# A change to a kernel

A Trainium2 kernel in raw Bass. Each change is traced through the code before it is run; then its result is given, and at the end why.

## The inputs

The reference program's inputs, by name, type and shape:

~~~text
x: float32 [6250, 256]
src: int32 [106250]
dst: int32 [106250]
edge_attr_64: float32 [106250, 64]
L0_gnn_W: float32 [256, 256]
L0_gnn_A: float32 [1, 576]
L1_gnn_W_in: float32 [256, 256]
L1_gnn_b_in: float32 [256]
L1_gnn_W_agg: float32 [3, 256, 256]
L1_gnn_W_self: float32 [3, 256, 256]
L1_gnn_b_hid: float32 [3, 256]
L1_gnn_W_out: float32 [256, 256]
L1_gnn_b_out: float32 [256]
L2_gnn_W_f: float32 [128, 256]
L2_gnn_W_b: float32 [128, 256]
L2_gnn_bias_param: float32 [256]
L3_gnn_W: float32 [256, 256]
~~~

## The kernel

This version passes the check below. Parts that the changes do not touch are left out, as marked.

~~~python
import concourse.bass as bass
from concourse import mybir
from contextlib import ExitStack
FP32 = mybir.dt.float32
I32 = mybir.dt.int32
BF16 = mybir.dt.bfloat16
ALU = mybir.AluOpType
ACT = mybir.ActivationFunctionType
AX = mybir.AxisListType
P = 128
N_NODES = 6250
N_EDGES = 106250
F = 256
E_DIM = 64
NT = -(-N_NODES // P)
NPAD = NT * P
LAST = N_NODES - (NT - 1) * P
J = 8
GE = P * J
NG = -(-N_EDGES // GE)
# ... lines 21 to 24 left out
BIG = 2.0 ** 126
# ... lines 26 to 29 left out
ALPHA = 0.2
def copy(eng, out, in_):
    return eng.tensor_scalar(out, in_, 1.0, None, ALU.mult)
# ... lines 33 to 36 left out
class Chain:
    def __init__(self, eng, sem, base=0):
        self.eng, self.sem, self.base, self.n = eng, sem, base, 0
    def __call__(self, ins):
        self.n += 1
        ins.then_inc(self.sem, 1)
        self.eng.wait_ge(self.sem, self.base + self.n)
class Kernel:
# ... lines 45 to 47 left out
        sb, dram = self.sb, self.dram
# ... lines 49 to 55 left out
        self.bounds = sb("bounds", [1, 2, 2, NG], I32)
        self.ident = sb("ident", [P, P], FP32)
        self.ones = sb("ones", [P, P], FP32)
        self.before = sb("before", [P, P], FP32)
        self.col = sb("col", [P, P], FP32)
        self.node_id = sb("node_id", [P, NT], FP32)
        self.tile_no = sb("tile_no", [P, NT], FP32)
        self.neg_base = sb("neg_base", [P, NT], FP32)
    def sb(self, name, shape, dt):
        return self.ctx.enter_context(self.nc.sbuf_tensor(name, shape, dt))
    def ps(self, name, shape, dt):
        return self.ctx.enter_context(self.nc.psum_tensor(name, shape, dt))
    def sem(self, scope, name):
        if scope not in self.scopes:
            self.scopes[scope] = handles = []
            scope.callback(self.nc.all_engine_barrier)
            scope.callback(self.nc.clear_and_free_semaphores, handles)
        self.scopes[scope].append(self.nc.alloc_semaphore(name))
        return self.scopes[scope][-1]
    def dram(self, name, shape, dt):
        return self.nc.dram_tensor(name, shape, dt, kind="Internal").ap()
    def constants(self):
        nc = self.nc
        with ExitStack() as c:
# ... lines 80 to 88 left out
            def _(pool):
                pool.memset(self.ident[:, :], 0.0).then_inc(filled, 1)
# ... lines 91 to 102 left out
            def _(dve):
                dve.wait_ge(ids_made, 3)
                dve.tensor_copy(self.col[:, :], iot[:, :]).then_inc(cast, 1)
                dve.tensor_copy(self.neg_base[:, :], iob[:, :]).then_inc(cast, 1)
# ... lines 107 to 109 left out
    def edges(self):
# ... lines 111 to 116 left out
        rec, place, logit_e = self.rec, self.place, self.logit_e
        with ExitStack() as c:
            def sb(name, shape, dt):
                return c.enter_context(nc.sbuf_tensor(name, shape, dt))
            def sem(name):
                return self.sem(c, name)
# ... lines 123 to 141 left out
            attr_free, steps, tile_steps, attr_steps = sem("attr_free"), sem("steps"), sem("tile_steps"), sem("attr_steps")
# ... lines 143 to 145 left out
            def _(sp):
# ... lines 147 to 157 left out
                sp.dma_start(self.rec_by_dst.rearrange("(g p j) c -> p g (j c)", p=P, j=J),
                             rec[:, :, :, :].rearrange("p g j c -> p g (j c)")).then_inc(stored, 16)
                sp.wait_ge(loaded, 16 * n_loads)
                sp.dma_start(self.key_row.rearrange("(g p j) -> p g j", p=P, j=J), ids[:, 1, :, :]).then_inc(stored, 16)
                with sp.Fori(0, (NG - 2) // 2) as i:
                    for q in range(2):
                        sp.wait_ge(attr_free, i * 2 + (q + 1))
                        sp.dma_start(at[:, q, :, :].rearrange("p j d -> p (j d)"),
                                     attr_full[bass.ds(i * 2 + q, 1), :, :].rearrange("g p x -> (g p) x")
# ... lines 167 to 179 left out
            def _(dve):
                dve.memset(ids[:, :, NG - 1, :], PAD_NODE).then_inc(padded, 1)
                dve.sem_inc(attr_free, 2)
                dve.wait_ge(loaded, 16 * n_loads)
                for w in range(2):
                    dve.tensor_copy(rec[:, :, :, w], ids[:, w, :, :]).then_inc(packed, 1)
                step = Chain(dve, steps)
# ... lines 187 to 191 left out
                with dve.Fori(0, NT) as b:
                    dve.tensor_scalar(is_b[:, :], tile_f[:, :], self.tile_no[:, bass.ds(b, 1)], 0.0,
                                      ALU.is_equal, ALU.add, accum_out=counts[:, bass.ds(b, 1)]).then_inc(tile_steps, 1)
# ... lines 195 to 197 left out
                step(dve.tensor_tensor_scan(upto[:, :], ones_s[:, 0:NT], total[:, :], 0.0, ALU.mult, ALU.add))
                step(dve.tensor_tensor(start[:, :], upto[:, :], total[:, :], ALU.subtract))
                step(dve.tensor_tensor(start[:, :], start[:, :], pc[:, 0, 0:NT], ALU.add))
                step(dve.tensor_scalar(start[:, :], start[:, :], 1.0, None, ALU.subtract))
                with dve.Fori(0, NT) as b:
                    tstep = Chain(dve, tile_steps, b * 4 + NT)
                    tile_no = self.tile_no[:, bass.ds(b, 1)]
                    tstep(dve.tensor_scalar(is_b[:, :], tile_f[:, :], tile_no, None, ALU.is_equal))
                    tstep(dve.tensor_tensor_scan(run[:, :], ones_s[:, :], is_b[:, :], start[:, bass.ds(b, 1)],
                                                 ALU.mult, ALU.add))
                    tstep(dve.tensor_tensor(here[:, :], is_b[:, :], run[:, :], ALU.mult))
                    tstep(dve.tensor_tensor(place_f[:, :], place_f[:, :], here[:, :], ALU.add))
                step(dve.tensor_copy(place[:, :], place_f[:, :]))
                dve.wait_ge(consts, 16)
                def logits(g, q, wait, base):
                    dve.wait_ge(attr_in[q], wait)
                    astep = Chain(dve, attr_steps, base)
                    astep(dve.tensor_tensor(prod[:, :, :], at[:, q, :, :],
                                            a_e[:, None, :].to_broadcast([P, J, E_DIM]), ALU.mult))
                    dve.sem_inc(attr_free, 1)
                    astep(dve.tensor_reduce(logit_e[:, bass.ds(g, 1), :].rearrange("p g j -> p (g j)"),
                                            prod[:, :, :], AX.X, ALU.add))
# ... lines 220 to 230 left out
    def ranges(self, order):
        nc = self.nc
        rec_dram = (self.rec_by_dst, self.rec_by_src)[order]
        with ExitStack() as c:
            def sb(name, shape, dt):
                return c.enter_context(nc.sbuf_tensor(f"{name}{order}", shape, dt))
            def sem(name):
                return self.sem(c, f"{name}{order}")
            rec = sb("rg_rec", [P, NG, J, 2], I32)
# ... lines 240 to 243 left out
            pT = c.enter_context(nc.psum_tensor(f"rg_pT{order}", [P, 2, P], FP32))
            pR = c.enter_context(nc.psum_tensor(f"rg_pR{order}", [1, 2, P], FP32))
            got, steps, turned, found = sem("rg_got"), sem("rg_steps"), sem("rg_turned"), sem("rg_found")
            block = c.enter_context(nc.Block())
            @block.sync
            def _(sp):
                sp.dma_start(rec[:, :, :, :].rearrange("p g j c -> p g (j c)"),
                             rec_dram.rearrange("(g p j) c -> p g (j c)", p=P, j=J)).then_inc(got, 16)
            @block.vector
            def _(dve):
                step = Chain(dve, steps)
                dve.wait_ge(got, 16)
                step(dve.tensor_copy(key[:, :, :], rec[:, :, :, 1 - order]))
                step(dve.tensor_reduce(ext[:, 0, :], key[:, :, :], AX.X, ALU.min))
                step(dve.tensor_reduce(ext[:, 1, :], key[:, :, :], AX.X, ALU.max))
                dve.wait_ge(turned, 1)
                step(dve.tensor_reduce(ext_t[:, 0:1], pT[0:NG, 0, :], AX.X, ALU.min))
                step(dve.tensor_reduce(ext_t[:, 1:2], pT[0:NG, 1, :], AX.X, ALU.max))
                step(dve.tensor_scalar(ext_t[:, 1:2], ext_t[:, 1:2], float(P), None, ALU.add))
                dve.wait_ge(turned, 2)
                step(dve.tensor_copy(ext_i[:, :, :], pR[:, :, 0:NG]))
                shift = P.bit_length() - 1
                dve.tensor_scalar(self.bounds[0:1, order, :, :], ext_i[:, :, :], shift, None,
# ... lines 267 to 269 left out
            def _(pe):
                pe.wait_ge(steps, 3)
                nc.tensor.transpose(pT[0:NG, 0, :], ext[:, 0, :], self.ident[:, :])
                nc.tensor.transpose(pT[0:NG, 1, :], ext[:, 1, :], self.ident[:, :]).then_inc(turned, 1)
                pe.wait_ge(steps, 6)
                nc.tensor.transpose(pR[:, 0, 0:NG], ext_t[:, 0:1], self.ident[0:NG, 0:NG])
                nc.tensor.transpose(pR[:, 1, 0:NG], ext_t[:, 1:2], self.ident[0:NG, 0:NG]).then_inc(turned, 1)
    def tiles_of_group(self, eng, order, g):
        return (eng.value_load(self.bounds[0:1, order, 0, bass.ds(g, 1)], min_val=0, max_val=NT - 1),
                eng.value_load(self.bounds[0:1, order, 1, bass.ds(g, 1)], min_val=1, max_val=NT))
    def aggregate(self, name, order, table, width, acc, at, zero, count=None):
# ... lines 281 to 283 left out
        R, GS = 4, 2
        SL, LAG = 4, 2
        tw = table.shape[1]
        with ExitStack() as c:
            def sb(nm, shape, dt):
                return c.enter_context(nc.sbuf_tensor(f"{name}_{nm}", shape, dt))
            def sem(nm):
                return self.sem(c, f"{name}_{nm}")
            rec = sb("rec", [P, R, J, 2], I32)
            rows = sb("rows", [P, GS, J, tw], BF16)
            krel = sb("krel", [P, J], FP32)
            hot = sb("hot", [P, SL * J, P], BF16)
            one = sb("one", [P, 1], BF16)
            sums = c.enter_context(nc.psum_tensor(f"{name}_sums", [P, SL * 512], FP32))
            if count is not None:
                members = c.enter_context(nc.psum_tensor(f"{name}_members", [P, SL * 512], FP32))
# ... lines 300 to 302 left out
            rec_free, rec_used = sem("rec_free"), sem("rec_used")
            pool_turns = sem("pool_turns")
            hot_ready, sums_ready, steps, zeroed, added = sem("hot_ready"), sem("sums_ready"), sem("steps"), sem("zeroed"), sem("added")
# ... lines 306 to 308 left out
            def _(sp):
                with sp.Fori(0, NG // R) as i:
                    for s in range(R):
                        sp.wait_ge(rec_free, i * R + (s + 1))
                        sp.wait_ge(rec_used, i * R + (s + 1))
                        sp.dma_start(rec[:, s, :, :].rearrange("p j c -> p (j c)"),
                                     recs[bass.ds(i * R + s, 1), :, :].rearrange("g p x -> (g p) x")).then_inc(rec_in[s], 16)
            @block.gpsimd
            def _(pool):
                with pool.Fori(0, NG // R) as i:
                    for s in range(R):
# ... lines 320 to 322 left out
                        pool.sem_inc(pool_turns, 1)
                        for j in range(J):
                            pool.indirect_dma_start(
                                out=rows[:, q, j, :], out_offset=None, in_=table,
                                in_offset=bass.IndirectOffsetOnAxis(ap=rec[:, s, j, order:order + 1], axis=0),
                            ).then_inc(rows_in[q][j], 16)
            @block.vector
            def _(dve):
                dve.memset(one[:, :], 1.0).then_inc(zeroed, 1)
                dve.memset(sums[:, (SL - LAG) * 512:SL * 512], 0.0).then_inc(zeroed, 1)
                if zero:
                    dve.memset(acc[:, :, at:at + width], 0.0).then_inc(zeroed, 1)
                if count is not None:
                    dve.memset(members[:, (SL - LAG) * 512:SL * 512], 0.0).then_inc(zeroed, 1)
                    dve.memset(count[:, :], 0.0).then_inc(zeroed, 1)
                dve.wait_ge(zeroed, n_zeroed)
                dve.sem_inc(rec_free, R)
                dve.sem_inc(added, LAG)
                dve.sem_inc(hot_ready, 1)
                npair = dve.alloc_register(f"{name}_dve_pairs")
                slot = dve.alloc_register(f"{name}_dve_slot")
                old_slot = dve.alloc_register(f"{name}_dve_old_slot")
                tiles = [dve.alloc_register(f"{name}_dve_tile{k}") for k in range(LAG)]
                dve.reg_mov(npair, 0)
                dve.reg_mov(slot, 0)
                dve.reg_mov(old_slot, SL - LAG)
                for r in tiles:
                    dve.reg_mov(r, 0)
                def add_old(n, sl, b):
                    cell = acc[:, bass.ds(b, 1), at:at + width].rearrange("p a w -> p (a w)")
                    dve.wait_ge(added, n + LAG)
                    if count is not None:
                        many = count[:, bass.ds(b, 1)]
                        dve.tensor_tensor(many, many, members[:, bass.ds(sl * 512, 1)], ALU.add).then_inc(steps, 1)
                    dve.tensor_tensor(cell, cell, sums[:, bass.ds(sl * 512, width)], ALU.add).then_inc(added, 1)
                K = 2 if count is not None else 1
                with dve.Fori(0, NG // R) as i:
                    for s in range(R):
                        dve.wait_ge(rec_in[s], i * 16 + 16)
                        lo, hi = self.tiles_of_group(dve, order, i * R + s)
                        with dve.Fori(lo, hi) as b:
                            n = dve.snap(npair)
                            sl = dve.snap(slot, min_val=0, max_val=SL - 1)
                            old = dve.snap(old_slot, min_val=0, max_val=SL - 1)
                            b_old = dve.snap(tiles[0], min_val=0, max_val=NT - 1)
                            dve.wait_ge(hot_ready, n + 1)
                            dve.tensor_scalar(krel[:, :], rec[:, s, :, 1 - order], self.neg_base[:, bass.ds(b, 1)],
                                              None, ALU.add).then_inc(steps, 1)
                            dve.wait_ge(steps, n * K + 1)
                            dve.tensor_tensor(hot[:, bass.ds(sl * J, J), :], self.col[:, None, :].to_broadcast([P, J, P]),
                                              krel[:, :, None].to_broadcast([P, J, P]), ALU.is_equal).then_inc(hot_ready, 1)
                            dve.wait_ge(sums_ready, n + 1)
                            add_old(n, old, b_old)
                            for r, newer in zip(tiles, tiles[1:]):
                                dve.reg_mov(r, newer)
                            dve.reg_mov(tiles[-1], b)
                            dve.reg_add(npair, npair, 1)
                            dve.reg_alu(slot, npair, SL - 1, ALU.bitwise_and)
                            dve.reg_add(old_slot, npair, SL - LAG)
                            dve.reg_alu(old_slot, old_slot, SL - 1, ALU.bitwise_and)
                        dve.sem_inc(rec_free, 1)
                for r in tiles:
                    n = dve.snap(npair)
                    old = dve.snap(old_slot, min_val=0, max_val=SL - 1)
                    b_old = dve.snap(r, min_val=0, max_val=NT - 1)
                    dve.wait_ge(sums_ready, n + 1)
                    if count is not None:
                        dve.sem_inc(steps, 1)
                    add_old(n, old, b_old)
                    dve.reg_add(npair, npair, 1)
                    dve.reg_add(old_slot, npair, SL - LAG)
                    dve.reg_alu(old_slot, old_slot, SL - 1, ALU.bitwise_and)
                n = dve.snap(npair)
                dve.wait_ge(added, n + LAG)
                if count is not None:
                    dve.wait_ge(steps, n * K)
                dve.sem_inc(rec_free, 1)
            @block.tensor
            def _(pe):
                pe.wait_ge(zeroed, n_zeroed)
                pe.sem_inc(rows_free, GS)
                pe.sem_inc(rec_used, R)
                pe.sem_inc(sums_ready, LAG)
                npair = pe.alloc_register(f"{name}_pe_pairs")
                slot = pe.alloc_register(f"{name}_pe_slot")
                pe.reg_mov(npair, 0)
                pe.reg_mov(slot, 0)
                with pe.Fori(0, NG // R) as i:
                    for s in range(R):
                        q = s % GS
                        lo, hi = self.tiles_of_group(pe, order, i * R + s)
                        with pe.Fori(lo, hi) as b:
                            n = pe.snap(npair)
                            sl = pe.snap(slot, min_val=0, max_val=SL - 1)
                            pe.wait_ge(added, n + 1)
                            pe.wait_ge(hot_ready, n + 2)
                            out = sums[:, bass.ds(sl * 512, width)]
                            for j in range(J):
                                pe.wait_ge(rows_in[q][j], (i * (R // GS) + (s // GS + 1)) * 16)
                                hot_j = hot[:, bass.ds(sl * J + j, 1), :].rearrange("p a n -> p (a n)")
                                for part in range(3):
                                    last = nc.tensor.matmul(out, hot_j, rows[:, q, j, part * width:(part + 1) * width],
                                                            start=(j == 0 and part == 0), stop=(j == J - 1 and part == 2))
                                if count is not None:
                                    last = nc.tensor.matmul(members[:, bass.ds(sl * 512, 1)], hot_j, one[:, :],
                                                            start=(j == 0), stop=(j == J - 1))
                            last.then_inc(sums_ready, 1)
                            pe.reg_add(npair, npair, 1)
                            pe.reg_alu(slot, npair, SL - 1, ALU.bitwise_and)
                        pe.wait_ge(sums_ready, pe.snap(npair) + LAG)
                        pe.sem_inc(rows_free, 1)
                        pe.sem_inc(rec_used, 1)
    def attention(self, acc, a_dst, degree):
        nc = self.nc
        table, rec_all, place, logit_e = self.tab_z, self.rec, self.place, self.logit_e
        recs = self.rec_by_dst.rearrange("(g p j) c -> g p (j c)", p=P, j=J)
        R, GS = 4, 2
        with ExitStack() as c:
            def sb(nm, shape, dt):
                return c.enter_context(nc.sbuf_tensor(f"at_{nm}", shape, dt))
            def ps(nm, shape):
                return c.enter_context(nc.psum_tensor(f"at_{nm}", shape, FP32))
            def sem(nm):
                return self.sem(c, f"at_{nm}")
            rec = sb("rec", [P, R, J, 2], I32)
            keys = sb("keys", [P, GS, GE], I32)
            rows = sb("rows", [P, GS, J, W0], FP32)
            moved = sb("moved", [P, GS, J, 2], I32)
# ... lines 451 to 489 stand in the diff
                    for s in range(R):
                        q = s % GS
                        sp.wait_ge(rec_free, i * R + (s + 1))
                        sp.dma_start(rec[:, s, :, :].rearrange("p j c -> p (j c)"),
                                     recs[bass.ds(i * R + s, 1), :, :].rearrange("g p x -> (g p) x")).then_inc(rec_in[s], 16)
                        sp.wait_ge(keys_free, i * R + (s + 1))
                        sp.dma_start(keys[:, q, :],
                                     self.key_row.rearrange("(g e) -> g e", e=GE)[bass.ds(i * R + s, 1), :]
                                     .to_broadcast([P, GE])).then_inc(keys_in[q], 16)
            @block.gpsimd
            def _(pool):
                def scatter(g, q, reused):
                    if reused is not None:
                        pool.wait_ge(sent[q], reused)
                    pool.tensor_copy(moved[:, q, :, :], rec_all[:, bass.ds(g, 1), :, :].rearrange("p g j c -> p (g j) c")
                                     ).then_inc(copied, 1)
                    pool.tensor_copy(target[:, q, :], place[:, bass.ds(g * J, J)]).then_inc(copied, 1)
                    pool.wait_ge(copied, g * 2 + 2)
                    pool.sem_inc(pool_turns, 1)
                    for j in range(J):
                        pool.indirect_dma_start(
                            out=self.rec_by_src, in_=moved[:, q, j, :], in_offset=None,
                            out_offset=bass.IndirectOffsetOnAxis(ap=target[:, q, j:j + 1], axis=0),
                        ).then_inc(sent[q], 16)
                def gather(g, s, q, rec_at):
                    pool.wait_ge(rec_in[s], rec_at)
                    pool.wait_ge(rows_free, g + 1)
                    pool.sem_inc(pool_turns, 1)
                    for j in range(J):
                        pool.indirect_dma_start(
                            out=rows[:, q, j, :], out_offset=None, in_=table,
                            in_offset=bass.IndirectOffsetOnAxis(ap=rec[:, s, j, 0:1], axis=0),
                        ).then_inc(rows_in[q], 16)
                for s in range(R):
                    gather(s, s, s % GS, 16)
                    scatter(s, s % GS, None if s < GS else 16 * J * (s // GS))
                with pool.Fori(1, NG // R) as i:
                    for s in range(R):
                        gather(i * R + s, s, s % GS, i * 16 + 16)
                        scatter(i * R + s, s % GS, (i * (R // GS) + s // GS) * (16 * J))
                for q in range(GS):
                    pool.wait_ge(sent[q], 16 * J * (NG // GS))
            @block.vector
            def _(dve):
                dve.memset(acc[:, :, :], 0.0).then_inc(zeroed, 1)
# ... lines 535 to 545 stand in the diff
                        g = i * R + s
                        dve.wait_ge(rec_in[s], i * 16 + 16)
                        dve.wait_ge(rows_in[q], (i * (R // GS) + (s // GS + 1)) * (16 * J))
                        dve.tensor_tensor(u[:, :], rows[:, q, :, C_SRC],
# ... lines 550 to 614 stand in the diff
                        g = i * R + s
                        lo, hi = limits(pe, g)
# ... lines 617 to 639 stand in the diff
        nk = len(terms)
        with ExitStack() as c:
            def sb(nm, shape, dt):
                return c.enter_context(nc.sbuf_tensor(f"{name}_{nm}", shape, dt))
            def sem(nm):
                return self.sem(c, f"{name}_{nm}")
            xin = sb("xin", [P, 2, nk, F], FP32)
            xT = sb("xT", [P, 2, 2 * nk, P], FP32)
            weights, vecs, loads = [], [], []
            for k, (_, w) in enumerate(terms):
                if w.shape[0] == F:
                    weights.append(sb(f"w{k}", [P, 2, F], FP32))
                    loads.append((weights[k][:, :, :], w.rearrange("(c k) n -> k c n", k=P)))
                else:
                    weights.append(w)
            for k, v in enumerate(vectors):
                vecs.append(sb(f"v{k}", [P, v.shape[0]], FP32))
                loads.append((vecs[k][:, :], row_on_all(v)))
            buf = {nm: sb(nm, [P, 2] + shape, dt) for nm, shape, dt in bufs}
            pT = c.enter_context(nc.psum_tensor(f"{name}_pT", [P, 2, 4, P], FP32))
            pY = c.enter_context(nc.psum_tensor(f"{name}_pY", [P, 2, 512], FP32))
            loaded, prepared, fetched, turned, xT_ready = sem("loaded"), sem("prepared"), sem("fetched"), sem("turned"), sem("xT_ready")
            y_ready, finished, psteps, fsteps = sem("y_ready"), sem("finished"), sem("psteps"), sem("fsteps")
            stored = [sem(f"stored{s}") for s in range(2)]
            block = c.enter_context(nc.Block())
            def over_tiles(eng, body):
                body(0, 0, None)
                body(1, 1, None)
                with eng.Fori(1, NT // 2 - 1) as i:
# ... lines 669 to 673 left out
            def _(sp):
                for dst, src in loads:
                    sp.dma_start(dst, src).then_inc(loaded, 16)
                def body(t, s, used):
                    sp.wait_ge(finished, t + 1)
                    for rows, part in stores:
                        sp.dma_start(rows.rearrange("(b p) f -> b p f", p=P)[bass.ds(t, 1), :, :]
# ... lines 681 to 686 left out
            def _(dve):
                def prep(t):
# ... lines 689 to 691 left out
                    dve.sem_inc(prepared, 1)
                def body(t, s, used):
# ... lines 694 to 701 left out
                    dve.sem_inc(finished, 1)
# ... lines 703 to 708 left out
            def _(act):
# ... lines 710 to 716 left out
                def body(t, s, used):
                    act.wait_ge(turned, t + 1)
# ... lines 719 to 723 left out
            def _(pe):
                def turn(t, s):
                    pe.wait_ge(fetched, (t + 1) * nk)
                    for k in range(nk):
                        for h in range(2):
                            last = nc.tensor.transpose(pT[:, s, 2 * k + h, :], xin[:, s, k, h * P:(h + 1) * P],
                                                       self.ident[:, :])
                    last.then_inc(turned, 1)
                def body(t, s, used):
# ... lines 733 to 737 left out
                    for k in range(nk):
                        for h in range(2):
                            last = nc.tensor.matmul(pY[:, s, 0:F], xT[:, s, 2 * k + h, :], weights[k][:, h, :],
                                                    start=(k == 0 and h == 0), stop=(k == nk - 1 and h == 1))
                    last.then_inc(y_ready, 1)
# ... lines 743 to 749 left out
            def sem(nm):
                return self.sem(c, f"{name}_{nm}")
# ... lines 752 to 771 left out
    def moments(self, dve, step, t):
        step(copy(dve, self.xt[:, :], tile(self.x, t)))
        step(dve.bn_stats(self.bn[:, 0:6], self.xt[:, :]))
        dve.sem_inc(self.dve_turns, 1)
        step(dve.bn_aggr(self.bn[:, 6:8], self.bn[:, 0:6]))
        step(copy(dve, tile(self.moment, t), self.bn[:, 6:8]))
    def inverse_deviation(self, name):
        nc = self.nc
        with ExitStack() as c:
            added, rooted, inverted = (self.sem(c, f"{name}_{nm}") for nm in ("added", "rooted", "inverted"))
# ... lines 782 to 784 left out
            def _(dve):
                dve.tensor_scalar(var, var, EPS, None, ALU.add).then_inc(added, 1)
# ... lines 787 to 790 left out
            def _(act):
                act.wait_ge(added, 1)
                act.activation(var, var, ACT.Sqrt).then_inc(rooted, 1)
    def normalize(self, dve, step, t):
        x = tile(self.x, t)
        step(dve.tensor_scalar(x, x, self.moment[:, bass.ds(t, 1), 0], self.moment[:, bass.ds(t, 1), 1],
                               ALU.subtract, ALU.mult))
    def split(self, dve, step, parts, v, width):
        r = self.rest[:, 0:width]
        step(copy(dve, parts[0], v))
        step(dve.tensor_tensor(r, v, parts[0], ALU.subtract))
        step(dve.tensor_copy(parts[1], r))
        step(dve.tensor_tensor(parts[2], r, parts[1], ALU.subtract))
    def load_nodes(self):
        nc = self.nc
        x, w_z, w_f, w_b = (self.ins[n] for n in ("x", "L0_gnn_W", "L2_gnn_W_f", "L2_gnn_W_b"))
        with ExitStack() as c:
            wr = c.enter_context(nc.sbuf_tensor("ln_w", [P, 4, F], FP32))
            pw = c.enter_context(nc.psum_tensor("ln_pw", [P, 4, 2, P], FP32))
            cleared, nodes_in, w_in, turned, kept = (self.sem(c, f"ln_{n}")
                                                     for n in ("cleared", "nodes_in", "w_in", "turned", "kept"))
# ... lines 812 to 822 left out
            def _(dve):
                dve.memset(self.x[:, NT - 1, :], 0.0).then_inc(cleared, 1)
                dve.wait_ge(turned, 1)
# ... lines 826 to 830 left out
            def _(pe):
                pe.wait_ge(w_in, 48)
                for m in range(4):
                    for h in range(2):
                        last = nc.tensor.transpose(pw[:, m, h, :], wr[:, m, h * P:(h + 1) * P], self.ident[:, :])
                last.then_inc(turned, 1)
    def degree_factors(self):
        nc = self.nc
        with ExitStack() as c:
            steps, rooted = (self.sem(c, f"df_{n}") for n in ("steps", "rooted"))
# ... lines 841 to 844 left out
            def _(dve):
                step = Chain(dve, steps)
                step(dve.tensor_scalar(self.r_in[:, :], self.deg_src[:, :], 1.0, None, ALU.add))
                step(dve.tensor_scalar(self.r_out[:, :], self.deg_dst[:, :], 1.0, None, ALU.add))
# ... lines 849 to 854 left out
                step(dve.tensor_tensor(self.r_dst[:, :], safe[:, :], some[:, :], ALU.mult))
# ... lines 856 to 858 left out
            def _(act):
                act.wait_ge(steps, 4)
                for a in (self.r_in, self.r_out, safe):
                    act.activation(a[:, :], a[:, :], ACT.Sqrt).then_inc(rooted, 1)
    def finish_nodes(self):
        nc = self.nc
        CH = 7
        with ExitStack() as c:
            steps, stored = (self.sem(c, f"fn_{n}") for n in ("steps", "stored"))
            block = c.enter_context(nc.Block())
            @block.vector
            def _(dve):
                with dve.Fori(0, NT) as t:
                    step = Chain(dve, steps, t)
                    self.normalize(dve, step, t)
            @block.sync
            def _(sp):
                for b in range(0, NT - CH, CH):
                    sp.wait_ge(steps, b + CH)
# ... lines 878 to 880 left out
                sp.wait_ge(steps, NT)
# ... lines 882 to 885 left out
def tile(a, t):
    return a[:, bass.ds(t, 1), :].rearrange("p b f -> p (b f)")
def build(nc, ins, out):
    with ExitStack() as ctx:
        k = Kernel(nc, ctx, ins, out)
        sb = k.sb
        k.x = sb("x", [P, NT, F], FP32)
        k.acc = acc = sb("acc", [P, NT, F + 1], FP32)
        k.moment = sb("moment", [P, NT, 2], FP32)
        k.bn = sb("bn", [P, 8], FP32)
        k.dve_turns = ctx.enter_context(nc.semaphore("dve_turns"))
# ... lines 897 to 909 left out
        with ExitStack() as c:
            def scoped(name, shape, dt):
                return c.enter_context(nc.sbuf_tensor(name, shape, dt))
            k.rec = scoped("rec_all", [P, NG, J, 2], I32)
            k.place = scoped("place", [P, S], I32)
            k.logit_e = scoped("logit_e", [P, NG, J], FP32)
            a_dst = scoped("a_dst", [P, NT], FP32)
            k.edges()
            k.ranges(0)
            def finish_z(dve, step, t, y, buf, vec):
# ... lines 920 to 922 left out
                step(dve.tensor_tensor(k.tmp[:, :], z, vec[0][:, :], ALU.mult))
                step(dve.tensor_reduce(buf["row"][:, C_SRC:C_SRC + 1], k.tmp[:, :], AX.X, ALU.add))
                step(dve.tensor_tensor(k.tmp[:, :], z, vec[1][:, :], ALU.mult))
                step(dve.tensor_reduce(a_dst[:, bass.ds(t, 1)], k.tmp[:, :], AX.X, ALU.add))
            k.product("z", [(k.x, k.w_z)], [ins["L0_gnn_A"][0, 0:F], ins["L0_gnn_A"][0, F:2 * F]], finish_z, 6,
                      bufs=[("row", [W0], FP32)], stores=[(k.tab_z, lambda b, s: b["row"][:, s, :])])
            k.attention(acc, a_dst, k.deg_dst)
        k.ranges(1)
        def softmax_setup(dve, step):
            step(dve.tensor_scalar(acc[:, :, F], acc[:, :, F], 2.0 ** -100, None, ALU.max))
            step(dve.reciprocal(acc[:, :, F], acc[:, :, F]))
        def add_attention(dve, step, t, vec):
            x = tile(k.x, t)
            step(dve.scalar_tensor_tensor(x, tile(acc, t)[:, 0:F], acc[:, bass.ds(t, 1), F], x, ALU.mult, ALU.add))
        k.statistics("s0", add_attention, 1, softmax_setup)
        with ExitStack() as c:
# ... lines 939 to 944 left out
            def finish_in(dve, step, t, y, buf, vec):
                step(dve.tensor_tensor(tile(h, t), y, vec[0][:, :], ALU.add))
# ... lines 947 to 949 left out
            def mean(dve, step, t):
                a = tile(acc, t)[:, 0:F]
                step(dve.tensor_scalar(a, a, k.mean_src[:, bass.ds(t, 1)], None, ALU.mult))
            def finish_layer(dve, step, t, y, buf, vec):
                step(dve.tensor_tensor(k.tmp[:, :], y, vec[0][:, :], ALU.add))
                step(dve.tensor_scalar(tile(h, t), k.tmp[:, :], 0.0, None, ALU.max))
                k.split(dve, step, three(buf["parts"]), tile(h, t), F)
            for layer in range(3):
                k.aggregate(f"h{layer}", 1, k.tab_h[layer], F, acc, 0, True, count=k.deg_src if layer == 0 else None)
                if layer == 0:
                    k.degree_factors()
                k.product(f"l{layer}", [(acc, ins["L1_gnn_W_agg"][layer]), (h, ins["L1_gnn_W_self"][layer])],
# ... lines 962 to 964 left out
            def finish_out(dve, step, t, y, buf, vec):
                x = tile(k.x, t)
                step(dve.tensor_tensor(k.tmp[:, :], y, vec[0][:, :], ALU.add))
                step(dve.tensor_tensor(x, x, k.tmp[:, :], ALU.add))
# ... lines 969 to 971 left out
        def finish_fb(dve, step, t, y, buf, vec):
            for w, r in enumerate((k.r_out, k.r_in)):
                a = tile(acc, t)[:, w * H:(w + 1) * H]
                step(dve.tensor_scalar(a, y[:, w * H:(w + 1) * H], r[:, bass.ds(t, 1)], None, ALU.mult))
# ... lines 976 to 980 left out
        k.aggregate("f", 1, k.tab_fb[0], H, acc, 0, False)
# ... lines 982 to 1020 left out
~~~

## The check

Each version is built for the chip and then run in the instruction-level simulator with its race detector on. The run must end, and the outputs must be finite and agree with the reference within bounds. A version can fail by a data race, a semaphore race, a deadlock, NaN or inf, wrong values, a read of memory that it has not written, or a refusal by the build. The simulator fills memory that was never written with NaN and refuses most reads of bytes that still belong to an earlier tile.

## Change 1, to the kernel above

~~~diff
--- before.py
+++ after.py
@@ -451,39 +451,39 @@
             target = sb("target", [P, GS, J], I32)
             u = sb("u", [P, J], FP32)
             pen = sb("pen", [P, J, P], FP32)
-            enters = sb("enters", [P, J, P], FP32)
-            junk = sb("junk", [P, J, P], FP32)
-            hot_w = sb("hot_w", [P, J, P], FP32)
+            logit = sb("logit", [P, J, P], FP32)
+            leaky = sb("leaky", [P, J, P], FP32)
+            w = sb("w", [P, J, P], FP32)
+            w_e = sb("w_e", [P, J, P], FP32)
+            enters = sb("enters", [P, J, P], BF16)
             umax = sb("umax", [P, NT], FP32)
             mrun = sb("mrun", [P, NT], FP32)
             tmax = sb("tmax", [P, 1], FP32)
             lin = sb("lin", [P, 1], FP32)
-            adm = sb("adm", [P, 2], FP32)
+            mnew = sb("mnew", [P, 1], FP32)
+            mneg = sb("mneg", [P, 1], FP32)
             fell = sb("fell", [P, 1], FP32)
             keep = sb("keep", [P, 1], FP32)
+            keep_old = sb("keep_old", [P, 1], FP32)
+            wsum = sb("wsum", [P, 1], FP32)
             joined = sb("joined", [P, 1], FP32)
-            lg = sb("lg", [P, J], FP32)
-            lr = sb("lr", [P, J], FP32)
-            w = sb("w", [P, J], FP32)
-            krel = sb("krel", [P, J], FP32)
             u_on_nodes = ps("u_on_nodes", [P, J, P])
-            looked = ps("looked", [P, J, 64])
-            sums = ps("sums", [P, 512])
+            w_turned = ps("w_turned", [P, J, P])
+            sums = ps("sums", [P, 2 * 512])
             rec_in = [sem(f"rec_in{s}") for s in range(R)]
             rows_in = [sem(f"rows_in{s}") for s in range(GS)]
             keys_in = [sem(f"keys_in{s}") for s in range(GS)]
             sent = [sem(f"sent{s}") for s in range(GS)]
             rec_free, rows_free, keys_free = sem("rec_free"), sem("rows_free"), sem("keys_free")
             copied, zeroed, steps, u_ready, ub_ready = sem("copied"), sem("zeroed"), sem("steps"), sem("u_ready"), sem("ub_ready")
-            pen_ready, enters_ready, adm_ready, looked_up = sem("pen_ready"), sem("enters_ready"), sem("adm_ready"), sem("looked_up")
-            fell_ready, keep_ready, arg_ready, w_ready = sem("fell_ready"), sem("keep_ready"), sem("arg_ready"), sem("w_ready")
-            hot_ready, sums_ready = sem("hot_ready"), sem("sums_ready")
-            pool_turns, pe_turns, act_turns = sem("pool_turns"), sem("pe_turns"), sem("act_turns")
+            pen_ready, logit_ready, m_ready, fell_ready = sem("pen_ready"), sem("logit_ready"), sem("m_ready"), sem("fell_ready")
+            leaky_ready, w_ready, keep_ready, counted = sem("leaky_ready"), sem("w_ready"), sem("keep_ready"), sem("counted")
+            turned, w_e_ready, sums_ready, added = sem("turned"), sem("w_e_ready"), sem("sums_ready"), sem("added")
+            pool_turns = sem("pool_turns")
             block = c.enter_context(nc.Block())
-            K = 15
+            K = 7
             def limits(eng, g):
-                return (eng.value_load(self.bounds[0:1, 0, 0, bass.ds(g, 1)], min_val=0, max_val=NT - 1),
-                        eng.value_load(self.bounds[0:1, 0, 1, bass.ds(g, 1)], min_val=1, max_val=NT))
+                return self.tiles_of_group(eng, 0, g)
             @block.sync
             def _(sp):
                 with sp.Fori(0, NG // R) as i:
@@ -535,11 +535,22 @@
                 dve.memset(umax[:, :], -BIG).then_inc(zeroed, 1)
                 dve.memset(mrun[:, :], -BIG).then_inc(zeroed, 1)
                 dve.memset(degree[:, :], 0.0).then_inc(zeroed, 1)
-                dve.wait_ge(zeroed, 4)
+                dve.memset(sums[:, 512:1024], 0.0).then_inc(zeroed, 1)
+                dve.memset(keep_old[:, :], 1.0).then_inc(zeroed, 1)
+                dve.wait_ge(zeroed, 6)
                 dve.sem_inc(rec_free, R)
                 dve.sem_inc(keys_free, GS)
+                dve.sem_inc(added, 1)
                 npair = dve.alloc_register("at_dve_pairs")
+                slot = dve.alloc_register("at_dve_slot")
+                last_b = dve.alloc_register("at_dve_tile")
                 dve.reg_mov(npair, 0)
+                dve.reg_mov(slot, 0)
+                dve.reg_mov(last_b, 0)
+                def add_last(sl, b):
+                    cell = acc[:, bass.ds(b, 1), 0:F].rearrange("p a w -> p (a w)")
+                    return dve.scalar_tensor_tensor(cell, cell, keep_old[:, :], sums[:, bass.ds((1 - sl) * 512, F)],
+                                                    ALU.mult, ALU.add)
                 with dve.Fori(0, NG // R) as i:
                     for s in range(R):
                         q = s % GS
@@ -550,65 +561,89 @@
                                           logit_e[:, bass.ds(g, 1), :].rearrange("p g j -> p (g j)"), ALU.add).then_inc(u_ready, 1)
                         dve.wait_ge(u_ready, g + 1)
                         dve.wait_ge(keys_in[q], (i * (R // GS) + (s // GS + 1)) * 16)
-                        dve.wait_ge(ub_ready, g + 1)
                         lo, hi = limits(dve, g)
                         with dve.Fori(lo, hi) as b:
                             n = dve.snap(npair)
+                            sl = dve.snap(slot, min_val=0, max_val=1)
+                            b_last = dve.snap(last_b, min_val=0, max_val=NT - 1)
                             step = Chain(dve, steps, n * K)
                             at_b = bass.ds(b, 1)
+                            dve.wait_ge(counted, n + 1)
+                            dve.wait_ge(logit_ready, n + 1)
                             dve.tensor_scalar(pen[:, :, :], keys[:, q, :].rearrange("p (e j) -> p j e", j=J),
                                               self.node_id[:, at_b], -BIG, ALU.not_equal, ALU.mult).then_inc(pen_ready, 1)
                             dve.wait_ge(pen_ready, n + 1)
-                            step(dve.tensor_tensor(junk[:, :, :], u_on_nodes[:, :, :], pen[:, :, :], ALU.add))
-                            step(dve.tensor_reduce(tmax[:, :], junk[:, :, :], AX.XY, ALU.max))
+                            dve.wait_ge(ub_ready, g + 1)
+                            dve.wait_ge(leaky_ready, n + 1)
+                            dve.tensor_tensor_reduce(out=logit[:, :, :], in0=u_on_nodes[:, :, :], in1=pen[:, :, :], scale=1.0,
+                                                     scalar=-BIG, op0=ALU.add, op1=ALU.max,
+                                                     accum_out=tmax[:, :]).then_inc(logit_ready, 1)
+                            dve.wait_ge(logit_ready, n + 2)
                             step(dve.tensor_tensor(umax[:, at_b], umax[:, at_b], tmax[:, :], ALU.max))
-                            step(copy(dve, adm[:, 0:1], a_dst[:, at_b]))
                             step(dve.tensor_tensor(lin[:, :], umax[:, at_b], a_dst[:, at_b], ALU.add))
-                            step(dve.scalar_tensor_tensor(adm[:, 1:2], lin[:, :], ALPHA, lin[:, :], ALU.mult, ALU.max))
-                            step(dve.tensor_tensor(fell[:, :], mrun[:, at_b], adm[:, 1:2], ALU.subtract))
-                            step(copy(dve, mrun[:, at_b], adm[:, 1:2]))
-                            step(dve.tensor_scalar(krel[:, :], rec[:, s, :, 1], self.neg_base[:, at_b], None, ALU.add))
-                            dve.wait_ge(looked_up, n + 1)
-                            step(dve.tensor_tensor(lg[:, :], u[:, :], looked[:, :, 0], ALU.add))
-                            step(dve.scalar_tensor_tensor(lr[:, :], lg[:, :], ALPHA, lg[:, :], ALU.mult, ALU.max))
-                            step(dve.tensor_tensor(lr[:, :], lr[:, :], looked[:, :, 1], ALU.subtract))
-                            step(dve.tensor_scalar(lr[:, :], lr[:, :], 0.0, None, ALU.min))
-                            dve.wait_ge(w_ready, n + 1)
-                            for j in range(J):
-                                last = dve.tensor_scalar(hot_w[:, j, :], self.col[:, :], krel[:, j:j + 1], w[:, j:j + 1],
-                                                         ALU.is_equal, ALU.mult)
-                            last.then_inc(hot_ready, 1)
-                            dve.wait_ge(enters_ready, n + 1)
+                            step(dve.scalar_tensor_tensor(mnew[:, :], lin[:, :], ALPHA, lin[:, :], ALU.mult, ALU.max))
+                            dve.tensor_scalar(mneg[:, :], mnew[:, :], -1.0, None, ALU.mult).then_inc(m_ready, 1)
+                            dve.tensor_tensor(fell[:, :], mrun[:, at_b], mnew[:, :], ALU.subtract).then_inc(fell_ready, 1)
+                            dve.wait_ge(fell_ready, n + 1)
+                            step(copy(dve, mrun[:, at_b], mnew[:, :]))
+                            dve.wait_ge(sums_ready, n + 1)
+                            add_last(sl, b_last).then_inc(added, 1)
+                            for half in range(2):
+                                dve.wait_ge(turned, n * 2 + half + 1)
+                                js = slice(half * J // 2, (half + 1) * J // 2)
+                                dve.tensor_copy(w_e[:, js, :], w_turned[:, js, :]).then_inc(w_e_ready, 1)
+                            dve.wait_ge(keep_ready, n + 1)
+                            den = acc[:, at_b, F:F + 1].rearrange("p a w -> p (a w)")
+                            step(dve.scalar_tensor_tensor(den, den, keep[:, :], wsum[:, :], ALU.mult, ALU.add))
+                            dve.wait_ge(added, n + 2)
+                            step(dve.tensor_scalar(keep_old[:, :], keep[:, :], 1.0, None, ALU.mult))
+                            dve.wait_ge(counted, n + 2)
                             step(dve.tensor_tensor(degree[:, at_b], degree[:, at_b], joined[:, :], ALU.add))
-                            dve.wait_ge(keep_ready, n + 1)
-                            dve.wait_ge(sums_ready, n + 1)
-                            cell = acc[:, at_b, :].rearrange("p a w -> p (a w)")
-                            step(dve.scalar_tensor_tensor(cell, cell, keep[:, :], sums[:, 0:F + 1], ALU.mult, ALU.add))
                             assert step.n == K
+                            dve.reg_mov(last_b, b)
                             dve.reg_add(npair, npair, 1)
+                            dve.reg_sub(slot, 1, slot)
                         dve.sem_inc(rec_free, 1)
                         dve.sem_inc(keys_free, 1)
+                n = dve.snap(npair)
+                sl = dve.snap(slot, min_val=0, max_val=1)
+                b_last = dve.snap(last_b, min_val=0, max_val=NT - 1)
+                dve.wait_ge(sums_ready, n + 1)
+                add_last(sl, b_last).then_inc(added, 1)
+                dve.wait_ge(added, n + 2)
+                dve.sem_inc(rec_free, 1)
             @block.scalar
             def _(act):
+                act.sem_inc(leaky_ready, 1)
+                act.sem_inc(counted, 1)
                 npair = act.alloc_register("at_act_pairs")
                 act.reg_mov(npair, 0)
                 with act.Fori(0, NG) as g:
                     lo, hi = limits(act, g)
                     with act.Fori(lo, hi) as b:
                         n = act.snap(npair)
+                        act.wait_ge(logit_ready, n + 2)
+                        act.activation(leaky[:, :, :], logit[:, :, :], ACT.Prelu, bias=a_dst[:, bass.ds(b, 1)], scale=1.0,
+                                       alpha=ALPHA).then_inc(leaky_ready, 1)
+                        act.wait_ge(leaky_ready, n + 2)
+                        act.wait_ge(m_ready, n + 1)
+                        act.activation(w[:, :, :], leaky[:, :, :], ACT.Exp, bias=mneg[:, :], scale=1.0,
+                                       accum_out=wsum[:, :]).then_inc(w_ready, 1)
+                        act.wait_ge(fell_ready, n + 1)
+                        act.activation(keep[:, :], fell[:, :], ACT.Exp).then_inc(keep_ready, 1)
                         act.wait_ge(pen_ready, n + 1)
                         act.activation(enters[:, :, :], pen[:, :, :], ACT.Identity, bias=1.0, scale=1.0 / BIG,
-                                       accum_out=joined[:, :]).then_inc(enters_ready, 1)
-                        act.wait_ge(steps, n * K + 7)
-                        act.activation(keep[:, :], fell[:, :], ACT.Exp).then_inc(keep_ready, 1)
-                        act.wait_ge(steps, n * K + 13)
-                        act.activation(w[:, :], lr[:, :], ACT.Exp).then_inc(w_ready, 1)
+                                       accum_out=joined[:, :]).then_inc(counted, 1)
                         act.reg_add(npair, npair, 1)
             @block.tensor
             def _(pe):
+                pe.wait_ge(zeroed, 6)
                 pe.sem_inc(rows_free, GS)
+                pe.sem_inc(sums_ready, 1)
                 npair = pe.alloc_register("at_pe_pairs")
+                slot = pe.alloc_register("at_pe_slot")
                 pe.reg_mov(npair, 0)
+                pe.reg_mov(slot, 0)
                 with pe.Fori(0, NG // R) as i:
                     for s in range(R):
                         q = s % GS
@@ -617,23 +652,26 @@
                         pe.wait_ge(rows_in[q], (i * (R // GS) + (s // GS + 1)) * (16 * J))
                         pe.wait_ge(u_ready, g + 1)
                         for j in range(J):
-                            last = nc.tensor.matmul(u_on_nodes[:, j, :], u[:, j:j + 1].to_broadcast([P, P]),
-                                                    self.ident[:, :], start=True, stop=True)
+                            last = nc.tensor.transpose(u_on_nodes[:, j, :], u[:, j:j + 1].to_broadcast([P, P]), self.ident[:, :])
                         last.then_inc(ub_ready, 1)
                         with pe.Fori(lo, hi) as b:
                             n = pe.snap(npair)
-                            pe.wait_ge(enters_ready, n + 1)
-                            pe.wait_ge(steps, n * K + 6)
+                            sl = pe.snap(slot, min_val=0, max_val=1)
+                            pe.wait_ge(w_ready, n + 1)
                             for j in range(J):
-                                last = nc.tensor.matmul(looked[:, j, 0:2], enters[:, j, :], adm[:, :], start=True, stop=True)
-                            last.then_inc(looked_up, 1)
-                            pe.wait_ge(hot_ready, n + 1)
+                                last = nc.tensor.transpose(w_turned[:, j, :], w[:, j, :], self.ident[:, :])
+                                if j % (J // 2) == J // 2 - 1:
+                                    last.then_inc(turned, 1)
+                            pe.wait_ge(added, n + 1)
                             for j in range(J):
-                                last = nc.tensor.matmul(sums[:, 0:F + 1], hot_w[:, j, :], rows[:, q, j, 0:F + 1],
+                                if j % (J // 2) == 0:
+                                    pe.wait_ge(w_e_ready, n * 2 + (j // (J // 2) + 1))
+                                last = nc.tensor.matmul(sums[:, bass.ds(sl * 512, F)], w_e[:, j, :], rows[:, q, j, 0:F],
                                                         start=(j == 0), stop=(j == J - 1))
                             last.then_inc(sums_ready, 1)
                             pe.reg_add(npair, npair, 1)
-                        pe.wait_ge(sums_ready, pe.snap(npair))
+                            pe.reg_sub(slot, 1, slot)
+                        pe.wait_ge(sums_ready, pe.snap(npair) + 1)
                         pe.sem_inc(rows_free, 1)
     def product(self, name, terms, vectors, finish, finish_steps, prepare=None, prepare_steps=0, bufs=(), stores=()):
         nc = self.nc
~~~

### Trace

1. The diff, hunk by hunk.
 - Hunk 1, buffers: `enters` becomes BF16. `logit`, `leaky`, `w`, `w_e` arrive as [128, 8, 128] FP32. `junk`, `hot_w`, `adm`, `lg`, `lr`, `krel` go; `mnew`, `mneg`, `keep_old`, `wsum` come.
 - Hunk 1, PSUM: `looked` gives way to `w_turned`, and `sums` grows to [P, 1024].
 - Hunk 1, semaphores: new are `logit_ready`, `m_ready`, `leaky_ready`, `counted`, `turned`, `w_e_ready`, `added`. `K` becomes 7. `limits` calls `tiles_of_group`.
 - Hunk 2: two more memsets (count 6), `dve.sem_inc(added, 1)`, registers `slot` and `last_b`, helper `add_last`.
 - Hunk 3: new DVE pair body, with the sum of pair n-1 added in pair n; new ACT body; PE priming.
 - Hunk 4: PE transposes `w` into `w_turned`, then eight matmuls into a `sums` half.

2. Space. PSUM: `u_on_nodes` is 8 × 128 × 4 = 4096 bytes, 2 banks. `w_turned` is 2 banks and `sums` is 2 banks. That makes 6 of 8. A `sums` output starts at column 0 or 512, a bank start, with 256 columns, inside one bank. In SBUF four 4096-byte tiles and a 2048-byte tile replace three 4096-byte ones, about 6 KiB more. The two largest tiles, `x` and `acc`, are 50176 and 50372 bytes; the full total cannot be formed because lines are left out.

3. Operands. The `tensor_tensor_reduce` has one PSUM input (`u_on_nodes`) and one SBUF input (`pen`), which respects the limit of one PSUM tensor input per VectorE instruction. `add_last` takes `sums` from PSUM as its one PSUM tensor, with `cell` and `keep_old` in SBUF. The transposes are FP32 into FP32 PSUM. `enters` in BF16 holds only 0 or 1, and its accumulator goes to `joined`, which is FP32. No refusal is shown by these lines.

4. Which semaphores are primed? The waits of the first pair (n = 0) set against increments issued beforehand:
 - `added`: PE waits `pe.wait_ge(added, n + 1)`, which is 1; `dve.sem_inc(added, 1)` supplies it.
 - `sums_ready`: DVE waits for 1; `pe.sem_inc(sums_ready, 1)` supplies it, after `zeroed` reaches 6 from the six memsets.
 - `counted`: DVE waits for 1; `act.sem_inc(counted, 1)` supplies it.
 - `leaky_ready`: DVE waits for 1; `act.sem_inc(leaky_ready, 1)` supplies it.
 - `logit_ready`: DVE waits `dve.wait_ge(logit_ready, n + 1)`, which is 1. Supplier still to be found.

5. Where is `logit_ready` incremented? The printed lines and the diff together cover the engine blocks of `attention`.
 The sync block increments `rec_in` and `keys_in`. The gpsimd block increments `copied`, `pool_turns`, `sent` and `rows_in`. The ACT prologue has only `leaky_ready` and `counted`. The PE prologue has `rows_free` and `sums_ready`. The DVE prologue has `zeroed`, `rec_free`, `keys_free` and `added`.
 The single increment is `accum_out=tmax[:, :]).then_inc(logit_ready, 1)` on the DVE's own `tensor_tensor_reduce`.

6. Does that increment come before the wait? On DVE at n = 0 the order is `wait_ge(counted, 1)`, `wait_ge(logit_ready, 1)`, `tensor_scalar` into `pen`, `wait_ge(pen_ready, 1)`, `wait_ge(ub_ready, g + 1)`, `wait_ge(leaky_ready, 1)`, and only then the reduction. The reduction stands behind the wait in the same instruction stream, so it cannot be issued until `logit_ready` is already 1.
 The later line `dve.wait_ge(logit_ready, n + 2)` needs 2 after the first reduction, and ACT's `act.wait_ge(logit_ready, n + 2)` needs 2 as well. All three are numbered for a starting value of 1, the convention that `leaky_ready` and `counted` follow with their priming lines. Here the value starts at 0.

7. Could the pair loop be skipped, or the semaphore start nonzero? `limits` reads bounds with `lo` at least 0 and `hi` at least 1. The bounds run from the tile of the least key to one past that of the greatest, because `ranges` adds `P` to the maximum before the shift, so group 0 has at least one trip. The semaphore comes from `self.sem(c, "at_logit_ready")`, newly allocated, and the scope callback `clear_and_free_semaphores` clears semaphores when a scope ends. No printed line gives it a count. The wait therefore stays at 0 against 1.

8. Who then stalls? DVE stops at pair 0 before writing `pen`. ACT stops at `logit_ready >= 2` in pair 0. PE writes `u_on_nodes` for group 0, then stops at `pe.wait_ge(w_ready, 1)`, which only ACT's Exp supplies. The sync block gets past `rec_free` for s = 0..3 of its first trip but stops at `keys_free >= 3`, with `keys_free` at 2, since DVE adds to it only at the end of a group. The Pool stops at `rows_free` for g = 2, as PE has issued only 2. The cycle is closed on every schedule.

9. Remaining places, as if the count were right. `pen` is overwritten in pair n after `counted >= n + 1`, the completion of ACT's previous `enters` read. `logit` is overwritten after `leaky_ready >= n + 1`, ACT's previous Prelu. `w` is rewritten at n + 1 only after `m_ready`, issued by a DVE that has already passed both `turned` waits for pair n, so PE's reads of `w` are done. `wsum` and `keep` are re-read by DVE steps that end in their own waits before the next `m_ready` or `fell_ready`.

10. The `sums` halves: at n = 0 PE writes columns 0–255 while `add_last` reads from 512, the memset half in the other bank. At n = 1 PE writes half 1 after `added >= 2`, which is DVE's read of half 1 in pair 0. DVE reads half 0 after `sums_ready >= 2`. The ends match, and the tail's `sums_ready >= n + 1` covers the last group. `w_turned` is rewritten only after the next `w_ready`, behind DVE's copies of the earlier pair. `step.n`: `umax`, `lin`, `mnew`, the `mrun` copy, `den`, `keep_old` and `degree` make 7, equal to `K`. These close.

11. Weighing. No race or refusal was found to come ahead, and the wait on `logit_ready` in the first pair has no increment that can precede it. This is met on every schedule, before any attention value is produced. The forecast is a deadlock, seen by the simulator stopping.

Verdict before the run: it deadlocks (chance of passing: 3 in 100).

### Result

The version deadlocked.

~~~text
DeadlockException: Deadlock detected!
simulate(): machine quiescent with 21 timeline(s) still parked — deadlock:
  Core 0: DVE waits for an instruction of its own.
  The program has branches, so an instruction said to be still to come may never run.
  Core 0: DVE is stuck at I-14245 (FusedRegOps, just before kernel.py:573): at_logit_ready (Sem120) is 0 and must be >= 1. DVE I-15144 (ISA, kernel.py:578) would add 1, but comes 4 instructions after this wait, on the same engine; 3 more instructions would add to
~~~

## Trying a fix

Steps 5 and 6 found it: DVE is parked with `at_logit_ready` at 0 against 1, at the wait before `pen`, while its own reduction, four instructions later, would be the first to add 1. The message is cut after "3 more instructions". A priming count of 1 on DVE is missing.

~~~diff
--- before.py
+++ after.py
@@ -542,4 +542,5 @@
                 dve.sem_inc(keys_free, GS)
                 dve.sem_inc(added, 1)
+                dve.sem_inc(logit_ready, 1)
                 npair = dve.alloc_register("at_dve_pairs")
                 slot = dve.alloc_register("at_dve_slot")
~~~

With one count in advance, `n + 1` means that n reductions are done, and both waits for `n + 2` mean that the reduction of pair n is done, so `logit` and `tmax` stay guarded. The added line needs no memory and stands in DVE order before the loop. The remaining risk is a hidden fault in code that has not run yet, such as the halves of `sums` or the values of rows without an edge; the recounted semaphores close, so a pass is likely. Chance of passing: 90 in 100.

The patched version stopped with an error in the simulator.

~~~text
NotImplementedError: the simulator doesn't model ACTIVATE function Prelu
~~~

### A second try, on top of the first

The first fault is gone: the run passes the primed waits and reaches ACT's activation into `leaky`, a fault that the deadlock hid. The message says that the simulator has no model of `Prelu`. Change 1 brought in that function; the kernel before it used `Identity` and `Exp` in this block and took its leaky step on DVE as `ALPHA`, `ALU.mult`, `ALU.max`. A repair has to supply max(ALPHA * x, x) for x = `logit` + `a_dst` by functions that run. ACT can keep the biased pass as `Identity`. DVE then takes the maximum in place, after `leaky_ready` reaches n + 2 and before `mneg`. The step ends in its own wait, so `m_ready`, which ACT's Exp already awaits, also covers the new write. The chained steps become 8, and so must `K`.

~~~diff
--- before.py
+++ after.py
@@ -482,5 +482,5 @@
             pool_turns = sem("pool_turns")
             block = c.enter_context(nc.Block())
-            K = 7
+            K = 8
             def limits(eng, g):
                 return self.tiles_of_group(eng, 0, g)
@@ -584,4 +584,7 @@
                             step(dve.tensor_tensor(lin[:, :], umax[:, at_b], a_dst[:, at_b], ALU.add))
                             step(dve.scalar_tensor_tensor(mnew[:, :], lin[:, :], ALPHA, lin[:, :], ALU.mult, ALU.max))
+                            dve.wait_ge(leaky_ready, n + 2)
+                            step(dve.scalar_tensor_tensor(leaky[:, :, :], leaky[:, :, :], ALPHA, leaky[:, :, :],
+                                                          ALU.mult, ALU.max))
                             dve.tensor_scalar(mneg[:, :], mnew[:, :], -1.0, None, ALU.mult).then_inc(m_ready, 1)
                             dve.tensor_tensor(fell[:, :], mrun[:, at_b], mnew[:, :], ALU.subtract).then_inc(fell_ready, 1)
@@ -625,6 +628,6 @@
                         n = act.snap(npair)
                         act.wait_ge(logit_ready, n + 2)
-                        act.activation(leaky[:, :, :], logit[:, :, :], ACT.Prelu, bias=a_dst[:, bass.ds(b, 1)], scale=1.0,
-                                       alpha=ALPHA).then_inc(leaky_ready, 1)
+                        act.activation(leaky[:, :, :], logit[:, :, :], ACT.Identity, bias=a_dst[:, bass.ds(b, 1)],
+                                       scale=1.0).then_inc(leaky_ready, 1)
                         act.wait_ge(leaky_ready, n + 2)
                         act.wait_ge(m_ready, n + 1)
~~~

ACT's write of `leaky` comes before DVE's by `leaky_ready`, and DVE's comes before the Exp by `m_ready`. ACT's next write waits for the next reduction, behind both. No cycle arises, as the `Identity` pass needs only `logit_ready`. The step count is 8, equal to `K`, and no new tile is allocated. What remains is a hidden fault after this activation: the values of nodes that no edge has reached, or an operand form not yet run. Each looks unlikely. Chance of passing: 85 in 100.

The patched version passed the check.

The run confirms that both edits together build, end and agree with the reference (not run on a chip). The opening increment cures the deadlock. The second edit replaces a function that the simulator does not model with the same formula, so it shows no fault of a chip. It gives up part of the change: the leaky maximum over [P, J, P] moves from ACT to DVE, which now waits for ACT's biased pass before `mneg`.

## Why change 1 failed

The deciding rule, from the message and the code, is that an engine cannot pass a wait whose first increment lies behind it in its own stream. Before the change the `pen` write stood behind no such wait: `junk` and `tmax` were ordered by `steps`, through `Chain`, whose waits follow their increments. The Trainium skill's page on debugging hangs lists unsatisfiable semaphore waits as a cause of hangs, so a chip would hang too (not run).

The second fault is of another kind. A version can be checked only with functions that the simulator models. `Prelu` is a function that the hardware has: the Trainium skill's page on ScalarE activation tables describes how it picks its slope per side. The refusal therefore says nothing against it on a chip.

The trace in hindsight. The forecast of a deadlock was right, by the true cause. Steps 5 and 6 decided it and hold. Step 8 is false in one number: "gets past `rec_free` for s = 0..3". The sync block gets past it for s = 0, 1 and 2, then stops in that same s = 2 body at `keys_free` >= 3. Step 2's "two largest tiles" and step 7's bounds after the shift rest partly on left-out lines. The stop at pair 0 settles step 7's doubt that the loop is entered.

Step 3 looked at operands and found no refusal, but did not ask whether the simulator models each activation function; the first try's forecast did not either. `Prelu` showed once the deadlock was gone. The orders that steps 9 and 10 close lie beyond the first stop. The patched version passed with them in place, except that `leaky` there has a second writer, DVE.

To carry over. When a change adds a semaphore whose waits are numbered n + 1 before the increment and n + 2 after it, look for the opening increment of 1 ahead of the loop, one semaphore at a time. Then list each activation function that the change brings in and ask whether the check can run it.
